# A change to a kernel

A Trainium2 kernel in Tile for eight cores. Each change is traced through the code before it is run; then its result is given, and at the end why.

## The inputs

From the reference program:

~~~python
kernel_name = 'mk_adaln_d1_jaxref_r8_88c12a'
_drawn_inputs = setup_float32
def setup_float32(seed: int=0):
    np.random.seed(seed)
    _w = jnp.asarray
    def _L0_attn_setup():
        import math
        import jax, jax.numpy as jnp
        import numpy as np
        B, T, D = (2, 256, 256)
        NH, NKV = (32, 8)
        HD = D // NH
        key = jax.random.key(0)
        kx, kq, kk, kv, ko = jax.random.split(key, 5)
        s = 1.0 / math.sqrt(D)
        return {'x': jax.random.normal(kx, (B, T, D), dtype=jnp.float32), 'wq': jax.random.normal(kq, (D, NH * HD), dtype=jnp.float32) * s, 'wk': jax.random.normal(kk, (D, NKV * HD), dtype=jnp.float32) * s, 'wv': jax.random.normal(kv, (D, NKV * HD), dtype=jnp.float32) * s, 'wo': jax.random.normal(ko, (NH * HD, D), dtype=jnp.float32) * s}
    _L0_attn_in = _L0_attn_setup()
    def _L0_ffn_setup():
        import jax, jax.numpy as jnp
        import numpy as np
        TOP_K = 4
        key = jax.random.key(0)
        ks = jax.random.split(key, 8)
        B, S, D, E, H, HS = (2, 256, 256, 16, 128, 512)
        scaled = lambda k, shape, fan: jax.random.normal(k, shape, jnp.float32) * fan ** (-0.5)
        return {'x': jax.random.normal(ks[0], (B, S, D), jnp.float32), 'w_router': scaled(ks[1], (D, E), D), 'we1': scaled(ks[2], (E, D, H), D), 'we3': scaled(ks[3], (E, D, H), D), 'we2': scaled(ks[4], (E, H, D), H), 'ws1': scaled(ks[5], (D, HS), D), 'ws3': scaled(ks[6], (D, HS), D), 'ws2': scaled(ks[7], (HS, D), HS)}
    _L0_ffn_in = _L0_ffn_setup()
    _L0_c = _w((lambda *s: np.random.randn(*s).astype(np.float32) * 0.05)(2, 256))
    _L0_wmod = _w((lambda *s: np.random.randn(*s).astype(np.float32) * 0.05)(256, 6 * 256) * 256 ** (-0.5))
    _d = {'L0_attn_x': _L0_attn_in['x'], 'L0_attn_wq': _L0_attn_in['wq'], 'L0_attn_wk': _L0_attn_in['wk'], 'L0_attn_wv': _L0_attn_in['wv'], 'L0_attn_wo': _L0_attn_in['wo'], 'L0_ffn_w_router': _L0_ffn_in['w_router'], 'L0_ffn_we1': _L0_ffn_in['we1'], 'L0_ffn_we3': _L0_ffn_in['we3'], 'L0_ffn_we2': _L0_ffn_in['we2'], 'L0_ffn_ws1': _L0_ffn_in['ws1'], 'L0_ffn_ws3': _L0_ffn_in['ws3'], 'L0_ffn_ws2': _L0_ffn_in['ws2'], 'L0_c': _L0_c, 'L0_wmod': _L0_wmod}
    _x0 = _d['L0_attn_x']
    _d['L0_attn_x'] = jax.random.normal(jax.random.fold_in(jax.random.key(0), 1), (2, 1024, 256), dtype=_x0.dtype)
    del _x0
    return _d
def setup_float32(seed=0):
    import zlib
    import numpy as np
    out = dict(_drawn_inputs(seed))
    spreads = {}
    factors = {}
    for name, (base, spread) in spreads.items():
        noise = np.random.default_rng([zlib.crc32(name.encode()), seed]).standard_normal(out[name].shape)
        drawn = base * np.exp(spread * noise) if base else spread * noise
        out[name] = jnp.asarray(drawn.astype(out[name].dtype))
    for name, factor in factors.items():
        out[name] = (out[name] * factor).astype(out[name].dtype)
    return out
def setup_inputs():
    return {k: jnp.asarray(v).astype(jnp.bfloat16) for k, v in setup_float32(0).items()}
~~~

## The kernel

This version passes the check below.

~~~python
import concourse.bass as bass
from concourse import mybir
from concourse.libnrt import (
    PhysicalAddress,
    get_dma_mask_from_physical,
    logical_to_physical_core_id,
)
BF = mybir.dt.bfloat16
F32 = mybir.dt.float32
ACT = mybir.ActivationFunctionType
ALU = mybir.AluOpType
AX = mybir.AxisListType
ENG = mybir.EngineType
ALL8 = ("core_a", "core_b", "hbm")
QUAD = ("core_b", "hbm")
EPS = 1e-5
def input_shard_spec():
    return {
        "L0_attn_x": ("core_a", None, None),
        "L0_c": ("core_a", None),
        "L0_attn_wq": (None, QUAD),
        "L0_attn_wk": (None, QUAD),
        "L0_attn_wv": (None, QUAD),
    }
def core_plan(arm):
    me = arm.logical
    base = me - me % 8
    phys = [
        logical_to_physical_core_id(base + r, arm.node_id_4, trn_type="TRN2")
        for r in range(8)
    ]
    masks = [get_dma_mask_from_physical(phys[me % 8], p) for p in phys]
    return me % 8, phys, masks
def pick(mask, n, taken=0):
    free = [e for e in range(16) if (mask & ~taken) >> e & 1]
    assert len(free) >= n
    return sum(1 << e for e in free[:n])
CHUNKS = [[(0, 1), (2, 3)], [(4, 5)], [(6, 7)]]
def kernel(tc, ins, outs):
    nc = tc.nc
    x_d = ins["L0_attn_x"]
    out_d = outs[0]
    V, S, G, T, SY = nc.vector, nc.scalar, nc.gpsimd, nc.tensor, nc.sync
    n_of = [sum(32 * len(g) for g in c) for c in CHUNKS]
    where = {}
    for ci, c in enumerate(CHUNKS):
        off = 0
        for g in c:
            for qi in g:
                where[qi] = (ci, g, off)
            off += 32 * len(g)
    pid = SY.partition_id()
    rq = pid % 4
    with (
        tc.sbuf_pool(name="const", bufs=1) as cp,
        tc.sbuf_pool(name="work", bufs=2) as wp,
        tc.psum_pool(name="ps_s", bufs=2) as ps_s,
        tc.psum_pool(name="ps_o", bufs=1) as ps_o,
        tc.psum_pool(name="ps_m", bufs=3) as ps_m,
    ):
        yall = [cp.tile([n, 4, 64], BF, name=f"yall{i}") for i, n in enumerate(n_of)]
        gath = [cp.tile([n, 8, 256], BF, name=f"gath{i}") for i, n in enumerate(n_of)]
        def mt(shape, dt, name):
            return ps_m.tile(shape, dt, name=name, tag="m")
        xsb = cp.tile([128, 8, 256], BF, name="xsb")
        xt = x_d[0].rearrange("(t p) d -> p t d", p=128)
        ccol = cp.tile([128, 2], BF, name="ccol")
        wqr = cp.tile([128, 2, 64], BF, name="wqr")
        wkr = cp.tile([128, 2, 16], BF, name="wkr")
        wv = cp.tile([128, 2, 16], BF, name="wv")
        wmod = cp.tile([128, 2, 1536], BF, name="wmod")
        wmv = ins["L0_wmod"].rearrange("(p k) c -> p k c", k=2)
        warm = cp.tile([1, 2], F32, name="warm")
        SY.dma_start(out=xsb[:, 0:1, :], in_=xt[:, 0:1, :])
        S.dma_start(out=ccol[:], in_=ins["L0_c"].rearrange("o (p k) -> (o p) k", k=2))
        S.dma_start(out=wqr[:], in_=ins["L0_attn_wq"].rearrange("(p k) c -> p k c", k=2))
        SY.dma_start(out=wmod[:, :, 0:512], in_=wmv[:, :, 0:512])
        SY.dma_start(out=wkr[:], in_=ins["L0_attn_wk"].rearrange("(p k) c -> p k c", k=2))
        SY.dma_start(out=xsb[:, 1:2, :], in_=xt[:, 1:2, :])
        SY.dma_start(out=wv[:], in_=ins["L0_attn_wv"].rearrange("(p k) c -> p k c", k=2))
        SY.dma_start(out=xsb[:, 2:4, :], in_=xt[:, 2:4, :])
        SY.dma_start(out=xsb[:, 4:8, :], in_=xt[:, 4:8, :])
        wo = cp.tile([128, 2, 256], BF, name="wo")
        wr = cp.tile([128, 2, 2, 16], BF, name="wr")
        w1 = cp.tile([128, 16, 2, 128], BF, name="w1")
        w3 = cp.tile([128, 16, 2, 128], BF, name="w3")
        w2 = cp.tile([128, 16, 256], BF, name="w2")
        s1 = cp.tile([128, 2, 512], BF, name="s1")
        s3 = cp.tile([128, 2, 512], BF, name="s3")
        s2 = cp.tile([128, 4, 256], BF, name="s2")
        SY.dma_start(out=wmod[:, :, 512:1536], in_=wmv[:, :, 512:1536])
        SY.dma_start(out=wo[:], in_=ins["L0_attn_wo"].rearrange("(p k) c -> p k c", k=2))
        for h in range(2):
            SY.dma_start(out=wr[:, :, h, :], in_=ins["L0_ffn_w_router"].rearrange("(p k) c -> p k c", k=2))
        SY.dma_start(out=s1[:], in_=ins["L0_ffn_ws1"].rearrange("(p k) c -> p k c", k=2))
        SY.dma_start(out=s3[:], in_=ins["L0_ffn_ws3"].rearrange("(p k) c -> p k c", k=2))
        xres = []
        for ci, c in enumerate(CHUNKS):
            t = cp.tile([n_of[ci], 256], BF, name=f"xres{ci}")
            off = 0
            for g in c:
                L = 32 * len(g)
                xv = x_d[0, 128 * g[0] : 128 * g[0] + 4 * L, :].rearrange("(r i) d -> r i d", r=4)
                SY.dma_start(out=t[off : off + L, :], in_=xv[bass.ds(rq, 1), :, :].rearrange("o i d -> (o i) d"))
                off += L
            xres.append(t)
        SY.dma_start(out=w1[:], in_=ins["L0_ffn_we1"].rearrange("e (p k) h -> p e k h", k=2))
        SY.dma_start(out=w3[:], in_=ins["L0_ffn_we3"].rearrange("e (p k) h -> p e k h", k=2))
        SY.dma_start(out=s2[:], in_=ins["L0_ffn_ws2"].rearrange("(e p) d -> p e d", p=128))
        SY.dma_start(out=w2[:], in_=ins["L0_ffn_we2"].rearrange("e p d -> p e d"))
        identf = cp.tile([128, 128], F32, name="identf")
        ident = cp.tile([128, 128], BF, name="ident")
        mhalf = cp.tile([128, 2], F32, name="mhalf")
        V.memset(mhalf[:], -0.5)
        wqp = cp.tile([128, 2, 2, 128], BF, name="wqp")
        wkp = cp.tile([128, 2, 128], BF, name="wkp")
        V.memset(wqp[:], 0.0)
        V.memset(wkp[:], 0.0)
        vaug = cp.tile([128, 8, 2, 32], BF, name="vaug")
        V.memset(vaug[:], 0.0)
        V.memset(vaug[:, :, :, 8:9], 1.0)
        G.memset(identf[:], 1.0)
        G.affine_select(out=identf[:], in_=identf[:], pattern=[[-1, 128]], compare_op=ALU.is_equal, fill=0.0, base=0, channel_multiplier=1)
        V.tensor_copy(ident[:], identf[:])
        onecol = cp.tile([128, 1], F32, name="onecol")
        iv = identf[:].rearrange("p (c z) -> p z c", z=32)
        V.reduce_sum(onecol[:], iv[:, 8, :], axis=AX.X)
        fold = cp.tile([128, 2, 9], BF, name="fold")
        iw = ident[:].rearrange("p (t g z) -> p t g z", g=2, z=32)
        for t in range(2):
            for kk in range(2):
                qd = wqp[:, kk, :, 64 * t : 64 * t + 64].rearrange("p j (g z) -> p j g z", z=32)
                qs = wqr[:, kk, :].rearrange("p (g t j d) -> p t j g d", g=2, t=2, j=2)[:, t]
                V.tensor_copy(qd[:, :, :, 0:8], qs)
                V.tensor_scalar_mul(qd[:, :, :, 16:24], qs, -1.0)
            kv = wkp[:, :, 64 * t : 64 * t + 64].rearrange("p k (g z) -> p k g z", z=32)
            ks = wkr[:].rearrange("p k (g d) -> p k g d", g=2)
            V.tensor_copy(kv[:, :, :, 0:8], ks)
            V.tensor_scalar_mul(kv[:, :, :, 16:24], ks, -1.0)
        th_c = cp.tile([128, 2], F32, name="th_c")
        sc = cp.tile([128, 2], F32, name="sc")
        sch = cp.tile([128, 2], F32, name="sch")
        sc_hi = cp.tile([128, 2], BF, name="sc_hi")
        sc_lo = cp.tile([128, 2], BF, name="sc_lo")
        S.activation(th_c[:], ccol[:], ACT.Tanh, scale=0.5)
        V.scalar_tensor_tensor(sc[:], th_c[:], 1.0, ccol[:], op0=ALU.add, op1=ALU.mult)
        V.tensor_scalar_mul(sch[:], sc[:], 0.5)
        V.tensor_copy(sc_hi[:], sch[:])
        def vecs(secs, name):
            mvp = mt([128, 4], F32, "mvp")
            for m, sec in enumerate(secs):
                wsec = wmod[:, :, 256 * sec : 256 * sec + 256].rearrange("p k (c l) -> p k l c", l=2)
                for l in range(2):
                    for k in range(2):
                        T.matmul(mvp[:, 2 * m + l : 2 * m + l + 1], lhsT=wsec[:, k, l, :], rhs=sc_hi[:, k : k + 1], start=(k == 0), stop=(k == 1))
            mv = cp.tile([128, 4], F32, name=name)
            V.tensor_copy(mv[:, 0:2], mvp[:, 0:2])
            V.tensor_scalar_add(mv[:, 2:4], mvp[:, 2:4], 1.0)
            return mv
        schb = cp.tile([128, 2, 2, 128], BF, name="schb")
        def gate(sec, name):
            gp = mt([128, 256], F32, "gp")
            n = 0
            for part in range(2):
                for k in range(2):
                    T.matmul(gp[:], lhsT=schb[:, part, k, :], rhs=wmod[:, k, 256 * sec : 256 * sec + 256], start=(n == 0), stop=(n == 3))
                    n += 1
            mag = wp.tile([128, 256], F32, name="mag")
            sg = wp.tile([128, 256], F32, name="sg")
            o = cp.tile([128, 256], F32, name=name)
            S.activation(mag[:], gp[:], ACT.Abs, scale=2.0)
            V.tensor_scalar(sg[:], gp[:], 0.0, 0.5, op0=ALU.is_ge, op1=ALU.subtract)
            V.scalar_tensor_tensor(o[:], mag[:], 0.5, sg[:], op0=ALU.max, op1=ALU.mult)
            return o
        qt = cp.tile([128, 2, 1024], BF, name="qt")
        kt = cp.tile([128, 1024], BF, name="kt")
        blocks = [(0,), (1,), (2, 3), (4, 5), (6, 7)]
        stq = cp.tile([128, 5], F32, name="stq")
        stk = cp.tile([128, 5], F32, name="stk")
        def pre(bi):
            tiles = blocks[bi]
            L = len(tiles)
            t0, n = tiles[0], 128 * L
            tok = slice(128 * t0, 128 * t0 + n)
            mvs = wp.tile([128, 2, 2], F32, name="mvs")
            for i, t in enumerate(tiles):
                st = wp.tile([128, 6], F32, name="st")
                V.bn_stats(st[:], xsb[:, t, :])
                V.bn_aggr(mvs[:, i, :], st[:])
            ve = wp.tile([128, 2], F32, name="ve")
            rstd = wp.tile([128, 2], F32, name="rstd")
            V.tensor_scalar_add(ve[:, :L], mvs[:, :L, 1], EPS)
            G.tensor_tensor(rstd[:, :L], ve[:, :L], mhalf[:, :L], op=ALU.pow)
            xn = wp.tile([128, 2, 256], BF, name="xn")
            for i, t in enumerate(tiles):
                V.tensor_scalar(xn[:, i, :], xsb[:, t, :], mvs[:, i, 0:1], rstd[:, i : i + 1], op0=ALU.subtract, op1=ALU.mult)
            yield
            hp = mt([128, 2, 256], BF, "hp")
            for i in range(L):
                xv = xn[:, i, :].rearrange("p (c k) -> p k c", k=2)
                for k in range(2):
                    T.transpose(hp[:, k, 128 * i : 128 * i + 128], xv[:, k, :], ident[:])
            ht = wp.tile([128, 2, 256], BF, name="ht")
            for k in range(2):
                if bi < 2 and k == 0:
                    S.activation(ht[:, k, :n], hp[:, k, :n], ACT.Identity, bias=mva[:, k : k + 1], scale=mva[:, 2 + k : 3 + k])
                else:
                    V.tensor_scalar(ht[:, k, :n], hp[:, k, :n], mva[:, 2 + k : 3 + k], mva[:, k : k + 1], op0=ALU.mult, op1=ALU.add)
            yield
            kp = mt([128, 256], F32, "kp")
            for k in range(2):
                T.matmul(kp[:, :n], lhsT=wkp[:, k, :], rhs=ht[:, k, :n], start=(k == 0), stop=(k == 1))
            V.tensor_scalar(kt[:, tok], kp[:, :n], onecol[:], -1.0e30, op0=ALU.add, op1=ALU.max, accum_out=stk[:, bi : bi + 1])
            qp = mt([128, 2, 256], F32, "qp")
            for j in range(2):
                for k in range(2):
                    T.matmul(qp[:, j, :n], lhsT=wqp[:, k, j, :], rhs=ht[:, k, :n], start=(k == 0), stop=(k == 1))
            V.tensor_scalar(qt[:, :, tok], qp[:, :, :n], 0.0, -1.0e30, op0=ALU.add, op1=ALU.max, accum_out=stq[:, bi : bi + 1])
            vp = mt([128, 2, 2, 8], F32, "vp")
            for i in range(L):
                for k in range(2):
                    T.matmul(vp[:, i, :, :], lhsT=ht[:, k, 128 * i : 128 * i + 128], rhs=wv[:, k, :], start=(k == 0), stop=(k == 1))
            V.tensor_copy(vaug[:, t0 : t0 + L, :, 0:8], vp[:, :L])
            yield
        scale = 0.5 * 8.0 ** -0.5
        def scores(qi, cs, t):
            n = len(cs)
            sp = ps_s.tile([128, 2, 512], F32, name="sp")
            for i, c in enumerate(cs):
                for g in range(2):
                    r = 32 * (2 * t + g)
                    T.matmul(
                        sp[:, g, 256 * i : 256 * i + 256].rearrange("p (j q) -> p j q", j=2), lhsT=kt[r : r + 32, 128 * c : 128 * c + 128],
                        rhs=qt[r : r + 32, :, 128 * qi : 128 * qi + 128], start=True, stop=True)
            p = wp.tile([128, 2, 512], BF, name="p", bufs=8)
            S.activation(p[:, :, : 256 * n], sp[:, :, : 256 * n], ACT.Exp, scale=scale)
            if cs[-1] == qi:
                for g in range(2):
                    pv = p[:, g, 256 * n - 256 : 256 * n].rearrange("p (j q) -> p j q", q=128)
                    G.affine_select(out=pv, in_=pv, pattern=[[0, 2], [1, 128]], compare_op=ALU.is_ge, fill=0.0, base=0, channel_multiplier=-1)
            return p
        def values(op, qi, cs, t, p):
            for i, c in enumerate(cs):
                for g in range(2):
                    o = 32 * (2 * (c % 2) + g)
                    T.matmul(
                        op[o : o + 32, 256 * t : 256 * t + 256], lhsT=vaug[:, c, g, :], rhs=p[:, g, 256 * i : 256 * i + 256],
                        start=(c < 2 and t == 0), stop=(c + 2 > qi and t == 1), skip_group_check=True)
        ybuf = {}
        def finish_q(op, qi):
            rows = 128 if qi else 64
            osb = wp.tile([128, 512], BF, name="osb")
            V.tensor_copy(osb[:rows, :], op[:rows, :])
            return osb, rows
        def make_y(osb, rows, qi):
            tp = mt([128, 4, 2, 9], F32, "tp")
            for j in range(4):
                T.matmul(tp[:, j, :, :], lhsT=osb[:rows, 128 * j : 128 * j + 128], rhs=fold[:rows, :, :], start=True, stop=True)
            ci, grp, off = where[qi]
            i = grp.index(qi)
            if i == 0:
                ybuf[grp] = wp.tile([128, 2, 64], BF, name="y")
            y = ybuf[grp]
            rec = wp.tile([128, 4, 2, 1], F32, name="rec")
            V.reciprocal(rec[:], tp[:, :, :, 8:9])
            yv = y[:, i, :].rearrange("p (g j d) -> p j g d", g=2, j=4)
            for g in range(2):
                V.tensor_tensor(yv[:, :, g, :], tp[:, :, g, 0:8], rec[:, :, g, :].broadcast_to([128, 4, 8]), op=ALU.mult)
            return i == len(grp) - 1
        def send_y(cc, sem, grp):
            ci, _, off = where[grp[0]]
            y = ybuf[grp]
            L = 32 * len(grp)
            for arm in tc.SwitchCoreId([ENG.Pool], n=256):
                rank, phys, masks = core_plan(arm)
                b4, s = rank - rank % 4, rank % 4
                taken, trs = 0, []
                for r in range(4):
                    m = pick(masks[b4 + r], 4, taken)
                    taken |= m
                    pa = PhysicalAddress.from_phys(phys[b4 + r])
                    lo = L * r % 128
                    trs.append(bass.RemoteDMATransfer(
                        dma_engine_mask=m,
                        srcs=[y[lo : lo + L, L * r // 128, :]],
                        dsts=[bass.Dst(yall[ci][off : off + L, s, :], rid=pa.rid, pnc=pa.pnc, write_sem=sem.sem)],
                    ))
                cc.remote_dma_fused(trs)
        folds = {}
        def ffn(cc, ci):
            n = n_of[ci]
            W = 128 // n
            yield
            yield
            cc.wait_inc(ysem[ci], 16 * len(CHUNKS[ci]), acquire=[yall[ci][:]])
            yield
            ytp = mt([128, 2, n], BF, "ytp")
            yv = yall[ci][:].rearrange("p s e -> p (s e)").rearrange("p (c k) -> p k c", k=2)
            for k in range(2):
                T.transpose(ytp[:, k, :], yv[:, k, :], ident[:n, :n])
            yt = wp.tile([128, 2, n], BF, name="yt")
            V.tensor_copy(yt[:], ytp[:])
            yield
            ap = mt([n, 256], F32, "ap")
            for k in range(2):
                T.matmul(ap[:], lhsT=yt[:, k, :], rhs=wo[:, k, :], start=(k == 0), stop=(k == 1))
            x1 = wp.tile([n, 256], F32, name="x1")
            V.tensor_tensor(x1[:], ap[:], ga[:n, :], op=ALU.mult)
            V.tensor_tensor(x1[:], x1[:], xres[ci][:], op=ALU.add)
            st = wp.tile([n, 6], F32, name="st2")
            mv2 = wp.tile([n, 2], F32, name="mv2")
            V.bn_stats(st[:], x1[:])
            V.bn_aggr(mv2[:], st[:])
            ve = wp.tile([n, 1], F32, name="ve2")
            rstd = wp.tile([n, 1], F32, name="rstd2")
            V.tensor_scalar_add(ve[:], mv2[:, 1:2], EPS)
            G.tensor_tensor(rstd[:], ve[:], mhalf[:n, 0:1], op=ALU.pow)
            yield
            yield
            xn = wp.tile([n, 256], BF, name="xn2")
            V.tensor_scalar(xn[:], x1[:], mv2[:, 0:1], rstd[:], op0=ALU.subtract, op1=ALU.mult)
            yield
            hp = mt([128, 2, n], BF, "hp2")
            xv = xn[:].rearrange("p (c k) -> p k c", k=2)
            for k in range(2):
                T.transpose(hp[:, k, :], xv[:, k, :], ident[:n, :n])
            ht = wp.tile([128, 2, n], BF, name="ht2")
            for k in range(2):
                V.tensor_scalar(ht[:, k, :], hp[:, k, :], mvb[:, 2 + k : 3 + k], mvb[:, k : k + 1], op0=ALU.mult, op1=ALU.add)
            yield
            lp = mt([128, 16], F32, "lp")
            wrv = wr[:].rearrange("p k h e -> p k (h e)")
            for w in range(W):
                for k in range(2):
                    T.matmul(lp[w * n : w * n + n, :], lhsT=ht[:, k, :], rhs=wrv[:, k, w * 16 // W : w * 16 // W + 16], start=(k == 0), stop=(k == 1), skip_group_check=True)
            cw = wp.tile([128, 16], F32, name="cw")
            def router():
                lg = wp.tile([128, 16], F32, name="lg")
                V.tensor_copy(lg[:], lp[:])
                m8 = wp.tile([128, 8], F32, name="m8")
                V.max(m8[:], lg[:])
                nm = wp.tile([128, 1], F32, name="nm")
                V.tensor_scalar_mul(nm[:], m8[:, 0:1], -1.0)
                ex = wp.tile([128, 16], F32, name="ex")
                S.activation(ex[:], lg[:], ACT.Exp, bias=nm[:])
                em = wp.tile([128, 16], F32, name="em")
                sm = wp.tile([128, 1], F32, name="sm")
                V.scalar_tensor_tensor(em[:], lg[:], m8[:, 3:4], ex[:], op0=ALU.is_ge, op1=ALU.mult, accum_out=sm[:])
                rs = wp.tile([128, 1], F32, name="rs")
                V.reciprocal(rs[:], sm[:])
                V.tensor_scalar(cw[:], em[:], rs[:], 0.4, op0=ALU.mult, op1=ALU.mult)
            ne, ns = 16 // W, 4 // W
            order = list(range(ne, ne + ns)) + list(range(ne))
            groups = [order[i : i + 2] for i in range(0, ne + ns, 2)]
            if W == 4:
                groups = [[ne], [0, 1], [2, 3]]
            gt = wp.tile([128, ne + ns, 128], BF, name="gt")
            last = ci == len(CHUNKS) - 1
            def products(slots):
                ab = mt([128, 2, 256], F32, "ab")
                for x, (we, ws) in enumerate(((w1, s1), (w3, s3))):
                    for k in range(2):
                        for w in range(W):
                            m = len(slots)
                            if slots[0] >= ne:
                                c0 = 128 * (ns * w + slots[0] - ne)
                                rhs = ws[:, k, c0 : c0 + 128 * m]
                                o = ab[w * n : w * n + n, x, : 128 * m]
                            else:
                                e0 = w * ne + slots[0]
                                rhs = we[:, e0 : e0 + m, k, :]
                                o = ab[w * n : w * n + n, x, : 128 * m].rearrange("p (e h) -> p e h", h=128)
                            T.matmul(o, lhsT=ht[:, k, :], rhs=rhs, start=(k == 0), stop=(k == 1), skip_group_check=True)
                return ab
            def gated(slots, ab, gg, at):
                wd = 128 * len(slots)
                th = wp.tile([128, 256], F32, name="th", bufs=3)
                S.activation(th[:, :wd], ab[:, 0, :wd], ACT.Tanh, scale=0.5)
                u = wp.tile([128, 256], F32, name="u", bufs=3)
                V.scalar_tensor_tensor(u[:, :wd], th[:, :wd], 1.0, ab[:, 0, :wd], op0=ALU.add, op1=ALU.mult)
                if slots[0] >= ne:
                    V.scalar_tensor_tensor(gg[:, at : at + wd], u[:, :wd], 0.1, ab[:, 1, :wd], op0=ALU.mult, op1=ALU.mult)
                else:
                    for i, sl in enumerate(slots):
                        c = slice(128 * i, 128 * i + 128)
                        V.scalar_tensor_tensor(gg[:, at + 128 * i : at + 128 * i + 128], u[:, c], cw[:, sl : sl + 1], ab[:, 1, c], op0=ALU.mult, op1=ALU.mult)
            def turn(slots, gg):
                gp = mt([128, 4, 128], BF, "gp2")
                for i in range(len(slots)):
                    T.transpose(gp[:, i, :], gg[:, 128 * i : 128 * i + 128], ident[:])
                i = 0
                while i < len(slots):
                    m = 1
                    while i + m < len(slots) and slots[i + m] == slots[i] + m:
                        m += 1
                    if last:
                        S.copy(gt[:, slots[i] : slots[i] + m, :], gp[:, i : i + m, :])
                    else:
                        V.tensor_copy(gt[:, slots[i] : slots[i] + m, :], gp[:, i : i + m, :])
                    i += m
            prev = None
            done, gg, turns = [], None, []
            for gi in range(len(groups) + 1):
                if gi < len(groups):
                    ab = products(groups[gi])
                    if gi == 0:
                        router()
                if prev:
                    if gg is None:
                        gg = wp.tile([128, 512], BF, name="gg")
                    gated(*prev, gg, 128 * len(done))
                    done += prev[0]
                if turns:
                    yield
                    turn(*turns.pop())
                if len(done) >= 3 or gi == len(groups):
                    turns.append((done, gg))
                    done, gg = [], None
                prev = (groups[gi], ab) if gi < len(groups) else None
                yield
            turn(*turns.pop())
            yield
            acc = mt([128, 256], F32, "moe")
            for i, sl in enumerate(order):
                for w in range(W):
                    rw = w2[:, w * ne + sl, :] if sl < ne else s2[:, w * ns + sl - ne, :]
                    T.matmul(acc[w * n : w * n + n, :], lhsT=gt[:, sl, w * n : w * n + n], rhs=rw, start=(i == 0), stop=(i == ne + ns - 1), skip_group_check=True)
                if i % 4 == 3 and i < ne + ns - 1:
                    yield
            xo = wp.tile([n, 256], BF, name="xo")
            if W == 1:
                t2 = wp.tile([128, 256], F32, name="t2f")
                V.tensor_tensor(t2[:], acc[:], gb[:], op=ALU.mult)
                V.tensor_tensor(xo[:], t2[:], x1[:], op=ALU.add)
            else:
                t2 = wp.tile([128, 256], BF, name="t2")
                V.tensor_tensor(t2[:], acc[:], gb[:], op=ALU.mult)
                if W not in folds:
                    f = cp.tile([128, n], BF, name=f"fold{W}")
                    V.tensor_tensor(f[:], ident[:, 0:n], ident[:, n : 2 * n], op=ALU.add)
                    for w in range(2, W):
                        V.tensor_tensor(f[:], f[:], ident[:, w * n : w * n + n], op=ALU.add)
                    folds[W] = f
                fp = mt([n, 256], F32, "fp")
                T.matmul(fp[:], lhsT=folds[W][:], rhs=t2[:], start=True, stop=True)
                V.tensor_tensor(xo[:], fp[:], x1[:], op=ALU.add)
            send_out(cc, osem[ci], ci, xo)
            store(cc, osem[ci], ci)
        def send_out(cc, sem, ci, xo):
            for arm in tc.SwitchCoreId([ENG.Pool], n=256):
                rank, phys, masks = core_plan(arm)
                pa = PhysicalAddress.from_phys(phys[0])
                cc.remote_dma_fused([bass.RemoteDMATransfer(
                    dma_engine_mask=pick(masks[0], 8),
                    srcs=[xo[:]],
                    dsts=[bass.Dst(gath[ci][:, rank, :], rid=pa.rid, pnc=pa.pnc, write_sem=sem.sem)],
                )])
        def store(cc, sem, ci):
            for arm in tc.SwitchCoreId([ENG.Pool, ENG.SP], n=256):
                rank, phys, masks = core_plan(arm)
                if rank == 0:
                    cc.wait_inc(sem, 64, acquire=[gath[ci][:]])
                    off = 0
                    for g in CHUNKS[ci]:
                        L = 32 * len(g)
                        for b in range(2):
                            ov = out_d[b, 128 * g[0] : 128 * g[0] + 4 * L, :].rearrange("(s i) d -> i s d", s=4)
                            SY.dma_start(out=ov, in_=gath[ci][off : off + L, 4 * b : 4 * b + 4, :])
                        off += L
        with tc.collective(
            replica_groups=[list(range(8))],
            shared_outs=[t[:] for t in yall + gath],
            sems=2 * len(CHUNKS),
        ) as cc:
            ysem, osem = cc.sems[: len(CHUNKS)], cc.sems[len(CHUNKS) :]
            with tc.manual_schedule(engines={ENG.PE, ENG.Activation}):
                pres = [pre(bi) for bi in range(len(blocks))]
                next(pres[0])
                mva = vecs((0, 1), "mva")
                next(pres[0])
                next(pres[1])
                next(pres[0])
                V.tensor_tensor(fold[:], iw[:, 0, :, 0:9], iw[:, 1, :, 0:9], op=ALU.add)
                next(pres[1])
                def prep():
                    nonlocal ga, gb, mvb
                    next(pres[1])
                    next(pres[2])
                    yield
                    for bi in range(2, len(blocks)):
                        next(pres[bi])
                        if bi + 1 < len(blocks):
                            next(pres[bi + 1])
                        yield
                        next(pres[bi])
                        if bi == 2:
                            V.tensor_copy(schb[:, 0, :, :], sc_hi[:].unsqueeze(2).broadcast_to([128, 2, 128]))
                            V.tensor_tensor(sc_lo[:], sch[:], sc_hi[:], op=ALU.subtract)
                            V.tensor_copy(schb[:, 1, :, :], sc_lo[:].unsqueeze(2).broadcast_to([128, 2, 128]))
                        yield
                    ga = gate(2, "ga")
                    yield
                    mvb = vecs((3, 4), "mvb")
                    yield
                    gb = gate(5, "gb")
                ga = gb = mvb = None
                bg = [prep()]
                units = []
                for qi in range(8):
                    for c in range(0, qi + 1, 2):
                        for t in range(2):
                            units.append((qi, tuple(range(c, min(c + 2, qi + 1))), t))
                ops = {}
                pend, todo = [], []
                def flush():
                    qi, cs, _, _ = pend[0]
                    if cs[0] == 0:
                        ops[qi] = ps_o.tile([128, 512], F32, name="op")
                    for t in range(2):
                        values(ops[qi], *pend.pop(0))
                    if cs[-1] == qi:
                        todo.append((qi, finish_q(ops[qi], qi)))
                def after():
                    while todo:
                        qi, (osb, rows) = todo.pop(0)
                        if make_y(osb, rows, qi):
                            ci, grp, off = where[qi]
                            send_y(cc, ysem[ci], grp)
                            if grp == CHUNKS[ci][-1]:
                                bg.append(ffn(cc, ci))
                def background():
                    for b in bg[:2]:
                        if next(b, "end") == "end":
                            bg.remove(b)
                for un, (qi, cs, t) in enumerate(units):
                    p = scores(qi, cs, t)
                    after()
                    if len(pend) >= 3:
                        flush()
                    pend.append((qi, cs, t, p))
                    background()
                while pend:
                    flush()
                    after()
                while bg:
                    background()
~~~

## The check

Each version is built for the chip and then run in the instruction-level simulator with its race detector on. The run must end, and the outputs must be finite and agree with the reference within bounds. A version can fail by a data race, a semaphore race, a deadlock, NaN or inf, wrong values, a read of memory that it has not written, or a refusal by the build. The simulator fills memory that was never written with NaN and refuses most reads of bytes that still belong to an earlier tile. Tile gives a tile its slot at its first write; tiles of one tag take their slots in the order in which the code first writes them, while other ready work may be reordered; a deadlock over slots is found when the kernel is built. The race detector takes semaphore waits and drains, with what follows from them, as order. Queue order serves between TensorE's matmuls and transposes, except in the row-tile case below; on another engine it does not order a compute instruction's write after an earlier compute instruction's read, whatever the distance. It also counts as data races, when nothing orders them, two engines on one PSUM bank and 32-partition quadrant, reads included; two matmuls from different row tiles of one tiling mode into one bank and quadrant; and two Pool instructions in which different Q7 cores both read or both write the same 16 partitions, the cores being counted from each operand's start partition. A wait on an engine's compute instruction covers its earlier compute instructions. Most reads of SBUF or PSUM bytes last written under another tensor's name are refused, padding included.

## Change 1, to the kernel above

~~~diff
--- before.py
+++ after.py
@@ -122,21 +122,20 @@
         G.memset(identf[:], 1.0)
         G.affine_select(out=identf[:], in_=identf[:], pattern=[[-1, 128]], compare_op=ALU.is_equal, fill=0.0, base=0, channel_multiplier=1)
         V.tensor_copy(ident[:], identf[:])
-        onecol = cp.tile([128, 1], F32, name="onecol")
-        iv = identf[:].rearrange("p (c z) -> p z c", z=32)
-        V.reduce_sum(onecol[:], iv[:, 8, :], axis=AX.X)
         fold = cp.tile([128, 2, 9], BF, name="fold")
         iw = ident[:].rearrange("p (t g z) -> p t g z", g=2, z=32)
         for t in range(2):
-            for kk in range(2):
-                qd = wqp[:, kk, :, 64 * t : 64 * t + 64].rearrange("p j (g z) -> p j g z", z=32)
-                qs = wqr[:, kk, :].rearrange("p (g t j d) -> p t j g d", g=2, t=2, j=2)[:, t]
-                V.tensor_copy(qd[:, :, :, 0:8], qs)
-                V.tensor_scalar_mul(qd[:, :, :, 16:24], qs, -1.0)
-            kv = wkp[:, :, 64 * t : 64 * t + 64].rearrange("p k (g z) -> p k g z", z=32)
-            ks = wkr[:].rearrange("p k (g d) -> p k g d", g=2)
-            V.tensor_copy(kv[:, :, :, 0:8], ks)
-            V.tensor_scalar_mul(kv[:, :, :, 16:24], ks, -1.0)
+            for sg, z0 in ((1.0, 0), (-1.0, 16)):
+                for kk in range(2):
+                    qd = wqp[:, kk].rearrange("p j (g t z) -> p t j g z", g=2, t=2)[:, t, :, :, z0 : z0 + 8]
+                    qs = wqr[:, kk, :].rearrange("p (g t j d) -> p t j g d", g=2, t=2, j=2)[:, t]
+                    V.tensor_scalar_mul(qd, qs, sg)
+                kd = wkp[:].rearrange("p k (g t z) -> p t k g z", g=2, t=2)[:, t, :, :, z0 : z0 + 8]
+                V.tensor_scalar_mul(kd, wkr[:].rearrange("p k (g d) -> p k g d", g=2), sg)
+        msk = cp.tile([128, 2], F32, name="msk")
+        iz = identf[:].rearrange("p (g t z) -> p t g z", g=2, t=2)
+        for t in range(2):
+            V.reduce_sum(msk[:, t : t + 1], iz[:, t], axis=AX.XY)
         th_c = cp.tile([128, 2], F32, name="th_c")
         sc = cp.tile([128, 2], F32, name="sc")
         sch = cp.tile([128, 2], F32, name="sch")
@@ -173,7 +172,7 @@
             V.scalar_tensor_tensor(o[:], mag[:], 0.5, sg[:], op0=ALU.max, op1=ALU.mult)
             return o
         qt = cp.tile([128, 2, 1024], BF, name="qt")
-        kt = cp.tile([128, 1024], BF, name="kt")
+        kt = cp.tile([128, 2, 1024], BF, name="kt")
         blocks = [(0,), (1,), (2, 3), (4, 5), (6, 7)]
         stq = cp.tile([128, 5], F32, name="stq")
         stk = cp.tile([128, 5], F32, name="stk")
@@ -210,7 +209,8 @@
             kp = mt([128, 256], F32, "kp")
             for k in range(2):
                 T.matmul(kp[:, :n], lhsT=wkp[:, k, :], rhs=ht[:, k, :n], start=(k == 0), stop=(k == 1))
-            V.tensor_scalar(kt[:, tok], kp[:, :n], onecol[:], -1.0e30, op0=ALU.add, op1=ALU.max, accum_out=stk[:, bi : bi + 1])
+            S.activation(kt[:, 1, tok], kp[:, :n], ACT.Copy, scale=msk[:, 1:2])
+            V.tensor_scalar(kt[:, 0, tok], kp[:, :n], msk[:, 0:1], -1.0e30, op0=ALU.mult, op1=ALU.max, accum_out=stk[:, bi : bi + 1])
             qp = mt([128, 2, 256], F32, "qp")
             for j in range(2):
                 for k in range(2):
@@ -223,29 +223,25 @@
             V.tensor_copy(vaug[:, t0 : t0 + L, :, 0:8], vp[:, :L])
             yield
         scale = 0.5 * 8.0 ** -0.5
-        def scores(qi, cs, t):
-            n = len(cs)
+        def scores(qi, c):
             sp = ps_s.tile([128, 2, 512], F32, name="sp")
-            for i, c in enumerate(cs):
+            for t in range(2):
                 for g in range(2):
-                    r = 32 * (2 * t + g)
                     T.matmul(
-                        sp[:, g, 256 * i : 256 * i + 256].rearrange("p (j q) -> p j q", j=2), lhsT=kt[r : r + 32, 128 * c : 128 * c + 128],
-                        rhs=qt[r : r + 32, :, 128 * qi : 128 * qi + 128], start=True, stop=True)
-            p = wp.tile([128, 2, 512], BF, name="p", bufs=8)
-            S.activation(p[:, :, : 256 * n], sp[:, :, : 256 * n], ACT.Exp, scale=scale)
-            if cs[-1] == qi:
-                for g in range(2):
-                    pv = p[:, g, 256 * n - 256 : 256 * n].rearrange("p (j q) -> p j q", q=128)
-                    G.affine_select(out=pv, in_=pv, pattern=[[0, 2], [1, 128]], compare_op=ALU.is_ge, fill=0.0, base=0, channel_multiplier=-1)
+                        sp[:, g, 256 * t : 256 * t + 256].rearrange("p (j q) -> p j q", j=2), lhsT=kt[64 * g : 64 * g + 64, t, 128 * c : 128 * c + 128],
+                        rhs=qt[64 * g : 64 * g + 64, :, 128 * qi : 128 * qi + 128], start=True, stop=True)
+            p = wp.tile([128, 2, 512], BF, name="p", bufs=6)
+            S.activation(p[:], sp[:], ACT.Exp, scale=scale)
+            if c == qi:
+                pv = p[:].rearrange("p g (j q) -> p (g j) q", q=128)
+                G.affine_select(out=pv, in_=pv, pattern=[[0, 8], [1, 128]], compare_op=ALU.is_ge, fill=0.0, base=0, channel_multiplier=-1)
             return p
-        def values(op, qi, cs, t, p):
-            for i, c in enumerate(cs):
-                for g in range(2):
-                    o = 32 * (2 * (c % 2) + g)
-                    T.matmul(
-                        op[o : o + 32, 256 * t : 256 * t + 256], lhsT=vaug[:, c, g, :], rhs=p[:, g, 256 * i : 256 * i + 256],
-                        start=(c < 2 and t == 0), stop=(c + 2 > qi and t == 1), skip_group_check=True)
+        def values(op, qi, c, p):
+            for g in range(2):
+                o = 32 * (2 * (c % 2) + g)
+                T.matmul(
+                    op[o : o + 32, :], lhsT=vaug[:, c, g, :], rhs=p[:, g, :],
+                    start=(c < 2), stop=(c + 2 > qi), skip_group_check=True)
         ybuf = {}
         def finish_q(op, qi):
             rows = 128 if qi else 64
@@ -505,20 +501,20 @@
                     gb = gate(5, "gb")
                 ga = gb = mvb = None
                 bg = [prep()]
-                units = []
-                for qi in range(8):
-                    for c in range(0, qi + 1, 2):
-                        for t in range(2):
-                            units.append((qi, tuple(range(c, min(c + 2, qi + 1))), t))
+                units = [(qi, c) for qi in range(8) for c in range(qi + 1)]
                 ops = {}
                 pend, todo = [], []
                 def flush():
-                    qi, cs, _, _ = pend[0]
-                    if cs[0] == 0:
-                        ops[qi] = ps_o.tile([128, 512], F32, name="op")
-                    for t in range(2):
-                        values(ops[qi], *pend.pop(0))
-                    if cs[-1] == qi:
+                    qi = pend[0][0]
+                    batch = [w for w in pend if w[0] == qi][:2]
+                    if len(batch) < 2 and batch[0][1] != qi:
+                        return
+                    del pend[: len(batch)]
+                    for _, c, p in batch:
+                        if c == 0:
+                            ops[qi] = ps_o.tile([128, 512], F32, name="op")
+                        values(ops[qi], qi, c, p)
+                    if c == qi:
                         todo.append((qi, finish_q(ops[qi], qi)))
                 def after():
                     while todo:
@@ -532,12 +528,12 @@
                     for b in bg[:2]:
                         if next(b, "end") == "end":
                             bg.remove(b)
-                for un, (qi, cs, t) in enumerate(units):
-                    p = scores(qi, cs, t)
+                for qi, c in units:
+                    p = scores(qi, c)
                     after()
-                    if len(pend) >= 3:
+                    if len(pend) >= 2:
                         flush()
-                    pend.append((qi, cs, t, p))
+                    pend.append((qi, c, p))
                     background()
                 while pend:
                     flush()
~~~

### Trace

1. The hunks, in order.
- Setup: `onecol` goes. `wqp`/`wkp` columns change from `(t g z)` to `(g t z)`. New `msk` [128,2] F32 is reduced from `identf`.
- `kt` grows to [128, 2, 1024] BF, 2 KiB more per partition.
- `pre`: one ScalarE and one VectorE write of `kt`, both from `kp` (pool tag `m`).
- `scores`/`values`: one unit per (qi, c), 64-row matmuls, `p` bufs 8 to 6, one mask call.
- Loop: 36 units replace 40, `flush` is rewritten, and the threshold is 2. No semaphore line changes, but the number and timing of `background()` calls do.

2. Layout. Output row is now 64g+32t+z. `qd` and `qs` are both [128, j2, g2, 8], and `kd` and `wkr` are both [128, k2, g2, 8]. `msk[p,t]` sums `identf` over g and z, so it is 1 where bit 5 of p equals t. `kt[64g:64g+64, t]` is therefore zero on the other t's rows, and the 64-row product keeps only head group t. Gaps stay zero from the memsets. `onecol` only met zero rows of q, so dropping it changes no value. `fold` indexes `op` rows 64(c%2)+32g, which are unchanged. Values agree.

3. `kp` has two reader engines on one bank. Both go through one tile, and Tile orders two engines on a bank. Activation takes scale as a [P,1] operand and may read PSUM; the VectorE op has one PSUM tensor and an F32 pointer scalar. `kt[:, 0]` and `kt[:, 1]` are both written before any score of that tile.

4. Do two row tiles meet in one bank? `sp[:, g, :]` is 2 KiB, one bank per g, and the rows are 64g. Bank g is always written by row tile g, for both t. `op[o:o+32, :]` is 512 fp32, one bank; each c%2,g has its own quadrant, with start at c<2. The Trainium skill's PSUM page makes the clearing per bank and quadrant, so the groups do not disturb each other.

5. Mask: `(g j)` merges (stride 128, count 8), and the condition q-p>=0 is as before. Columns 256t+128j+q match `make_y`.

6. `flush`. u0=(0,0): pend [00]. u1: [00,10]. u2=(1,1): flush 00 alone (c==qi), then [10,11]. u3: flush both, then [20]. u8=(3,2): flush 30,31, leaving [32]. u9: [32,33]. u10=(4,0): flush both, finishing q3. The last, (7,7), leaves [76,77], which drains. The early return is not met with pend full. At most three `p` tiles are pending or new, against six slots.

7. Are tiles prepared in time? After u0 prep finishes block 1; after u2 block 2 (tiles 2,3), and u3=(2,0) needs tile 2. After u4 come tiles 4,5; after u6 tiles 6,7. `ga`, `mvb`, `gb` come at u7, u8, u9, and prep ends at u9. In time.

8. When does each ffn step? q3 finishes in the flush at u10, so `after()` at u11 appends ffn(0); its step 1 is at u11. q5 is u15..u20; u20 leaves [54,55], u21 flushes, and `after()` at u22 appends ffn(1), with step 1 at u22. The offset is 11 steps. In the old loop q3's last pair u10,u11 flushed at u13 (ffn(0) step 1 at u14), and q5's u22,u23 flushed at u25 (ffn(1) at u26): offset 12.

9. ffn(0) has W=1 and 10 groups of two. Eight yields precede `lp`, so step 9 is gi=0, 10 gi=1, 11 gi=2 (four done, queued for `turn`), 12 gi=3 with a new `gg`, 13 its `turn`. The period is three: 14 gi=4, 15 gi=5, 16 turn, 17 gi=6, 18 gi=7, 19 turn, 20 gi=8 (groups 6,7 queued), 21 gi=9: `products` of group 9, and `gated` of group 8 into a fresh `gg`. Then `yield`, and only step 22 runs `turn` on the older `gg`. Between steps 21 and 22 ffn(0) holds two `gg` tiles; `wp` has bufs=2.

10. ffn(1) has W=2 and 5 groups. Step 9 (gi=0, `products([8,9])`) falls at u30, and step 10 (gi=1) at u31, together with ffn(0)'s step 21. `bg` order puts ffn(0) first. Step 10 writes `products([0,1])`, then `gg = wp.tile(...)` and `gated` of group 0: a third live `gg`. Its first write must wait for the transposes of ffn(0)'s step 22, issued at u32. Is that only a delay?

11. Tag `m` at u32, with three slots:
- ffn(0)'s group-9 `ab`, whose reader is `gated` in step 23;
- ffn(1)'s group-0 `ab`, read by `V.scalar_tensor_tensor(gg[:, at : at + wd], ..., ab[:, 1, :wd], ...)`, the very write waiting for a `gg` slot;
- ffn(1)'s group-1 `ab`, read in its step 11.
u32's `after()` has an empty `todo`, so nothing else frees or takes a slot. Step 22 begins with `gp = mt([128, 4, 128], BF, "gp2")`, which needs an `m` slot for its first transpose. PE order is fixed by `manual_schedule`, so no later PE work moves ahead.

12. The ring: `gp2` waits for group-0 `ab`; that waits for its `gg` write; that waits for the older `gg` to be released; that waits for the transposes into `gp2`. Can another slot open? Group-9 `ab` is read by step 23's `gated`, which writes the second `gg`, already held. Its tile is first written in time, but does its reader come free? That `gated` is after step 22 in code; its tanh sits on ScalarE, also in manual order, behind u33's `exp`, whose scores stand behind the stuck transpose on PE. Group-1 `ab` likewise has its tanh in u32 after step 22, and its V write needs the blocked `gg`. No slot opens.

13. Cross-check at the old offset of 12: ffn(1)'s step 10 pairs with ffn(0)'s step 22, and ffn(0) goes first, so the turn is issued before the third `gg` is written. That agrees with a passing kernel.

14. The arithmetic, layout, masks and PSUM banks hold. The shifted schedule makes a circular wait over `gg` and tag `m` at u31/u32, fixed by code order and met when the kernel is built. The forecast is a deadlock.

Verdict before the run: it deadlocks (chance of passing: 5 in 100).

### Result

The version deadlocked.

~~~text
concourse.bass_interp.DeadlockException: Deadlock detected!
Tile gg_1826 (needed by I-1831, InstTensorScalarPtr from kernel.py::378) is waiting for a slot of tag 'gg' (without tag= or offset=, a tile's tag is its name) of pool 'work' (bufs=2); all of that tag's slots are held by gg_1703, gg_1810.
Tile gp2_1843 (needed by I-1844, InstMatmult from kernel.py::386) is waiting for a slot of tag 'm' of pool 'ps_m' (bufs=3); all of that tag's slots are held by ab_1775, ab_1805, ab_1817.
If the tiles on a line above must be live at the same time, raise bufs= for their tag or give some of them another tag.
Core 0, ins I-1845, InstMatmult from kernel.py::386 deadlocked waiting for instruction I-1844, InstMatmult from kernel.py::386 to start in instruction I-1845
Core 0, ins I-1846, InstMatmult from kernel.py::386 deadlocked waiting for instruction I-1845, InstMatmult from kernel.py::386 to start in instruction I-1846
Core 0, ins I-1848, InstTensorCopy from kernel.py::395 deadlocked waiting for instruction I-1844, InstMatmult from kernel.py::386 to complete in instruction I-1848
Core 0, ins I-1848, InstTensorCopy from kernel.py::395 deadlocked waiting for instruction I-1846, InstMatmult from kernel.py::386 to complete in instruction I-1848
Core 0, ins I-1848, InstTensorCopy from kernel.py::395 deadlocked waiting for instruction I-1847, InstMatmult 
~~~

## Trying a fix

Steps 9 to 12 found it. gg_1826 is the third gg, with gg_1703 and gg_1810 holding bufs=2; gp2_1843 is step 22's turn, blocked by ab_1775, ab_1805 and ab_1817. A third gg slot breaks the ring and keeps the change's schedule. The message is cut after I-1847.

~~~diff
--- before.py
+++ after.py
@@ -404,5 +404,5 @@
                 if prev:
                     if gg is None:
-                        gg = wp.tile([128, 512], BF, name="gg")
+                        gg = wp.tile([128, 512], BF, name="gg", bufs=3)
                     gated(*prev, gg, 128 * len(done))
                     done += prev[0]
~~~

At u31 and again at u33 exactly three gg tiles are live, never four; ffn(2) starts its groups after ffn(0) and ffn(1) end. In code order tag m peaks at three, also with make_y's tp in the drain. The slot costs 1 KiB per partition, while p gives back 4 and kt takes 2. The remaining risk is a race or wrong value in the new layout that the deadlock hid. Chance of passing: 85 in 100.

The patched version passed the check.

The run confirms that a third `gg` slot ends the deadlock and that no further fault shows in the check; the patched version was not run on a chip. The patch cures the fault and keeps the whole change, at 1 KiB per partition. It still depends on the offset: each ffn can hold two `gg` across a `yield`, so an offset of 9, which pairs ffn(0)'s step 21 with ffn(1)'s step 12, would want four. The same line would be the place, with `bufs=4`.

## Why change 1 failed

A tile waits until its tag has a free slot, which is the message's own rule, while `tc.manual_schedule` fixes the order on PE and Activation. The kernel before the change has the same `gg` lines. There ffn(1) starts 12 units after ffn(0), so the turn of the older `gg` is issued before a third one is written; the new `units` and `flush` make the offset 11.

On a chip. The build stops while the instructions are being ordered, so no program exists and nothing reaches a chip.

The trace in hindsight. The trace's forecast was right, by the right cause. Steps 8 to 12 decided it, and they hold. The first result left steps 2 to 5 (layout, `kp` readers, banks, mask) unsettled, since the build stopped first. The patched version leaves those lines as changed and passes, so the check bears them out.

To carry over. When a change alters how many units a loop issues or when a result flushes, recount the step offset between interleaved background generators, and at each step pairing count the live tiles of every tag they share in code order, including tiles held across a `yield`.
